# A change to a kernel

A Trainium2 kernel in raw Bass. Each change is traced through the code before it is run; then its result is given, and at the end why.

## The inputs

From the reference program:

~~~python
kernel_name = 'mk_xattn_ffn_d1_seqx_r4_1576ee'
_drawn_inputs = setup_inputs
def setup_inputs(seed: int=0):
    np.random.seed(seed)
    _w = jnp.asarray
    def _rec_inputs():
        import jax
        import jax.numpy as jnp
        _rk = jax.random.key(seed)
        x = 7.22e-05 + 1 * jax.random.normal(jax.random.fold_in(_rk, 1), (32, 128, 512), jnp.float32)
        _lenS = 128 - jax.random.randint(jax.random.fold_in(_rk, 7), (32,), 0, max(1, 128 // 4) + 1, jnp.int32)
        _lenS2 = 128 - jax.random.randint(jax.random.fold_in(_rk, 8), (32,), 0, max(1, 128 // 4) + 1, jnp.int32)
        _ctx_2048P = jax.random.normal(jax.random.fold_in(_rk, 11), (32, 16, 512), jnp.float32)
        _ctx_2048c = jax.random.dirichlet(jax.random.fold_in(_rk, 511), 0.3 * jnp.ones((16,), jnp.float32), (32, 128))
        _ctx_2048t = jnp.einsum('bsk,bkd->bsd', _ctx_2048c, _ctx_2048P)
        _ctx_2048t = _ctx_2048t * jax.lax.rsqrt(jnp.mean(jnp.square(_ctx_2048t)) + 1e-12) * 0.953939
        ctx_2048 = 4.13588e-05 + 0.999923 * (_ctx_2048t + 0.3 * jax.random.normal(jax.random.fold_in(_rk, 611), (32, 128, 512), jnp.float32))
        return (x, ctx_2048)
    x, ctx_2048 = _rec_inputs()
    def _L0_xattn_setup():
        import jax, jax.numpy as jnp
        import numpy as np
        N_HEAD = 8
        key = jax.random.key(seed)
        k1, k2, k3 = jax.random.split(key, 3)
        b, d, m = (4, 256, 512)
        c, n = (256, 512)
        q = jax.random.normal(k1, (b, d, m), dtype=jnp.float32)
        k = jax.random.normal(k2, (d // d * b, d, n), dtype=jnp.float32).reshape(b, d, n)
        v = jax.random.normal(k3, (b, c, n), dtype=jnp.float32)
        return {'q': q, 'k': k, 'v': v}
    _L0_xattn_all = _L0_xattn_setup()
    _L0_xattn_in = {k: v for k, v in _L0_xattn_all.items() if k in ()}
    del _L0_xattn_all
    def _L0_ffn_setup():
        import jax, jax.numpy as jnp
        import numpy as np
        DIM = 512
        HIDDEN = 2048
        NUM_EXPERTS = 2
        BATCH, SEQ = (4, 256)
        key = jax.random.key(seed)
        k1, k2, k3, k4 = jax.random.split(key, 4)
        x = jax.random.normal(k1, (BATCH, SEQ, DIM), dtype=jnp.float32)
        w_router = jax.random.normal(k2, (NUM_EXPERTS, DIM), dtype=jnp.float32) * (1.0 / np.sqrt(DIM))
        w_fc = jax.random.normal(k3, (NUM_EXPERTS, HIDDEN, DIM), dtype=jnp.float32) * (1.0 / np.sqrt(DIM))
        w_proj = jax.random.normal(k4, (NUM_EXPERTS, DIM, HIDDEN), dtype=jnp.float32) * (1.0 / np.sqrt(HIDDEN))
        return {'x': x, 'w_router': w_router, 'w_fc': w_fc, 'w_proj': w_proj}
    _L0_ffn_all = _L0_ffn_setup()
    _L0_ffn_in = {k: v for k, v in _L0_ffn_all.items() if k in ('w_router', 'w_fc', 'w_proj')}
    del _L0_ffn_all
    return {'x': x, 'ctx_2048': ctx_2048, 'L0_ffn_w_router': _L0_ffn_in['w_router'], 'L0_ffn_w_fc': _L0_ffn_in['w_fc'], 'L0_ffn_w_proj': _L0_ffn_in['w_proj']}
def setup_inputs(seed=0):
    import zlib
    import numpy as np
    out = dict(_drawn_inputs(seed))
    spreads = {}
    factors = {}
    for name, (base, spread) in spreads.items():
        noise = np.random.default_rng([zlib.crc32(name.encode()), seed]).standard_normal(out[name].shape)
        drawn = base * np.exp(spread * noise) if base else spread * noise
        out[name] = jnp.asarray(drawn.astype(out[name].dtype))
    for name, factor in factors.items():
        out[name] = (out[name] * factor).astype(out[name].dtype)
    return out
~~~

## The kernel

This version passes the check below. Parts that the changes do not touch are left out, as marked.

~~~python
from contextlib import ExitStack
import concourse.bass as bass
from concourse import mybir
ALU = mybir.AluOpType
ACT = mybir.ActivationFunctionType
AX = mybir.AxisListType
F32 = mybir.dt.float32
BF16 = mybir.dt.bfloat16
I32 = mybir.dt.int32
F32R = mybir.dt.float32r
P = 128
def wait(eng, sem, value):
    if not isinstance(value, int) or value > 0:
        eng.wait_ge(sem, value)
def build_program(nc, x, ctx, w_router, w_fc, w_proj, out):
    NB, D, M = x.shape
    H = 8
    DH = D // H
    NCH = M // P
    GH = 4
    NG = H // GH
    NQ = NG * NCH
    NE, HID, _ = w_fc.shape
    NTOK = NB * D
    CAP = NTOK + P
    NT = CAP // P
    KC = M // P
    HH = HID // 2
    HS = HH // 512
    HC = HH // P
    HI, LO = 0, 1
    ROW = M + 4
    LEAD = 4
    SPLIT = 6
    KR = SPLIT * DH
    EPS = 1e-5
    SCALE = 1.0 / float(DH) ** 0.5
    RING = 3
    K_PART = [0, 1, 0, 1, 2, 0]
    Q_PART = [0, 0, 1, 1, 0, 2]
    assert D == P and M == 512 and NQ == H and NB == NE * HID // P
    sorted_rows = nc.dram_tensor("sorted_rows", (CAP, ROW), F32, kind="Internal").ap()
    partial = nc.dram_tensor("partial", (CAP, M), F32, kind="Internal").ap()
    up_t = nc.dram_tensor("up_t", (2, P, NE, 2, KC, HH), F32, kind="Internal").ap()
    down_t = nc.dram_tensor("down_t", (2, P, NE, 2, HC, M), F32, kind="Internal").ap()
# ... lines 46 to 49 left out
    def wfc_block(n):
        return wfc_rows[(n // 8) % 2 * (HID // P) + n // 16 * HC + n % 8]
    def wpr_block(n):
        return wpr_rows[n // 4, :, bass.ds((n % 4) * 512, 512)]
    with ExitStack() as outer:
        def sem(name):
            return outer.enter_context(nc.semaphore(name))
        def psum(name, shape):
            return outer.enter_context(nc.psum_tensor(name, shape, F32))
        def keep(name, shape, dt):
            return outer.enter_context(nc.sbuf_tensor(name, shape, dt))
# ... lines 61 to 70 left out
        def sb(name, shape, dt):
            return inner.enter_context(nc.sbuf_tensor(name, shape, dt))
        kst = sb("kst", [P, RING, H, M], BF16)
        qst = sb("qst", [P, RING, H, M], BF16)
        probs = sb("probs", [P, 4, GH, M], F32)
# ... lines 76 to 122 left out
        def sb2(name, shape, dt):
            return second.enter_context(nc.sbuf_tensor(name, shape, dt))
# ... lines 125 to 145 left out
        const_a, const_ready = sem("const_a"), sem("const_ready")
        v_const = sem("v_const")
        wdiff_ready = sem("wdiff_ready")
        k1_done, krest_done, k2_done, k3_done = (sem(n) for n in ("k1_done", "krest_done", "k2_done", "k3_done"))
        q1_done, qrest_done, q2_done, q3_done = (sem(n) for n in ("q1_done", "qrest_done", "q2_done", "q3_done"))
# ... lines 151 to 172 left out
        down_loaded = [sem("down_loaded0"), sem("down_loaded1"), sem("down_loaded2")]
        rows_loaded, part_loaded, part_stored = sem("rows_loaded"), sem("part_loaded"), sem("part_stored")
        f_hi_done, a_hi_done = sem("f_hi_done"), sem("a_hi_done")
        f_ln_done, f_t, f_t_moved = sem("f_ln_done"), sem("f_t"), sem("f_t_moved")
# ... lines 177 to 183 left out
        def has(b):
            return not isinstance(b, int) or 0 <= b < NB
        def iterations(eng, emit):
            for it in range(-3, 2):
                emit(it)
            with eng.Fori(2, NB - 4) as it:
                emit(it)
            for it in range(NB - 4, NB + 1):
                emit(it)
        def score_head(it, s):
            return (it + 1, s + LEAD) if s < H - LEAD else (it + 2, s + LEAD - H)
        MORE = NCH
        V_ORDER = [(s, j) for s in range(NQ) for j in range(NCH + (s in (0, 2, 4, 6)))]
        A_ORDER = [(s, j) for s in range(NQ) for j in range(GH + (s in (1, 3, 5, 6)))]
        def quad(it, s):
            return (it, s + 1) if s < NQ - 1 else (it + 1, 0)
        def v_exists(it, s, j):
            return has(score_head(it, s)[0]) if j < MORE else has(it + {0: -1, 2: -1, 4: 1, 6: 0}[s])
        def a_exists(it, s, j):
            return has(quad(it, s)[0]) if j < MORE else has(it + {1: 0, 3: 0, 5: 3, 6: -1}[s])
        def filled(order, exists, it, place):
            if not isinstance(it, int):
                return it * len(order) + (filled(order, exists, 2, place) - 2 * len(order))
            return sum(exists(t, *entry) for t in range(-3, NB + 1) for n, entry in enumerate(order)
                       if (t - it) * len(order) + n < place)
        def v_through(it, s, j):
            return filled(V_ORDER, v_exists, it, V_ORDER.index((s, j)) + 1)
        def a_through(it, s, j):
            return filled(A_ORDER, a_exists, it, A_ORDER.index((s, j)) + 1)
        def v_slot(it, s, j):
            n = V_ORDER.index((s, j))
            return v_bank[n % len(v_bank)], filled(V_ORDER, v_exists, it, n - len(v_bank) + 1)
        def a_slot(it, s, j):
            n = A_ORDER.index((s, j))
            return a_bank[n % len(a_bank)], filled(A_ORDER, a_exists, it, n - len(a_bank) + 1)
        def settled(eng):
            eng.sem_inc(passed, 1)
        block = outer.enter_context(nc.Block())
        @block.sync
        def _(sp):
# ... lines 224 to 227 left out
            def load_inputs(b):
                wait(sp, krest_done, b)
                wait(sp, k1_done, b)
                if not isinstance(b, int) or b > 0:
                    sp.wait_ge(a_read, a_through(b - 4, 5, MORE))
                sp.dma_start(c_in[:, :], ctx_dh[b]).then_inc(c_loaded, 16)
                wait(sp, q_done, b)
                sp.dma_start(x_in[:, :], x_dh[b]).then_inc(x_loaded, 16)
# ... lines 236 to 238 left out
            def step(it):
                if has(it + 2):
                    b = it + 2
                    if not isinstance(b, int) or b >= RING:
                        sp.wait_ge(a_filled, a_through(it - 1, 6, GH - 1))
                        settled(sp)
                    wait(sp, k3_done, b + 1)
                    for n, part in enumerate(K_PART):
                        if part == 0:
                            wait(sp, k1_done, b + 1)
                        if part == 1:
                            wait(sp, k2_done, b + 1)
                        sp.dma_start(kst[n * DH:(n + 1) * DH, b % RING, :, :],
                                     kparts[:, part, :]).then_inc(k_stacked, 16)
                if has(it - 1):
                    if not isinstance(it, int) or it > 1:
                        sp.wait_ge(v_read, v_through(it - 1, 2, MORE))
                    sp.dma_start(x_res[:, :], x[it - 1]).then_inc(res_loaded, 16)
# ... lines 257 to 266 left out
                if has(it + 1):
                    b = it + 1
                    for n, made in ((0, c1_done), (1, c2_done)):
                        sp.wait_ge(made, b + 1)
                        sp.dma_start(qst[KR + n:KR + n + 1, b % RING, :, :],
                                     cparts[:, n, :]).then_inc(c_stacked, 16)
                if has(it):
                    store_weights(it, 1)
                if has(it + 4):
                    load_inputs(it + 4)
                if isinstance(it, int) and NB - 4 <= it < NB:
                    sp.wait_ge(w_stored[0], 32 * it)
                    load_up(0, (it - NB + 4) // 2, it % 2)
            def load_up(p, e, part):
                if e == 1:
                    sp.dma_start(up_sb[:, 1, part, :, :].bitcast(F32),
                                 up_t[p, :, 1, part, :, :]).then_inc(up_loaded, 16)
                    return
                for hs in range(HS):
                    load_up_slice(p, hs, part)
            def load_up_slice(p, hs, part):
                sp.dma_start(up_sb[:, 0, part, :, hs * 512:(hs + 1) * 512].bitcast(F32),
                             up_t[p, :, 0, part, :, hs * 512:(hs + 1) * 512]).then_inc(up_slice_loaded[hs], 16)
            def store_weights(it, w):
                if w == 0:
                    def dst(part):
                        return up_t[it // 16, :, (it // 8) % 2, part, :, bass.ds(it % 8 * P, P)]
                else:
                    def dst(part):
                        return down_t[(it % 4) // 2, :, it // 16, part, bass.ds((it % 2) * 4, 4),
                                      bass.ds((it // 4) % 4 * P, P)]
                sp.wait_ge(w_split[w], it + 1)
                settled(sp)
                sp.dma_start(dst(HI), w_hi[w][:, :, :].bitcast(F32)).then_inc(w_stored[w], 16)
                sp.dma_start(dst(LO), w_lo[w][:, :, :].bitcast(F32)).then_inc(w_stored[w], 16)
                if has(it + 1):
                    block_of = (wfc_block, wpr_block)[w]
                    sp.dma_start(wst[w][:, :], block_of(it + 1)).then_inc(wst_loaded[w], 16)
            iterations(sp, step)
            def load_down(p, e):
                slot = e if p == 0 else 2 - e
                for part in (HI, LO):
                    sp.dma_start(down_sb[:, slot, part, :, :].bitcast(F32),
                                 down_t[p, :, e, part, :, :]).then_inc(down_loaded[slot], 16)
            sp.wait_ge(scalar_left, 1)
            sp.wait_ge(vector_left, 1)
            sp.wait_ge(scattered, 16 * NB)
            sp.wait_ge(padded, 16)
            def load_rows(n):
                if not isinstance(n, int) or n >= 3:
                    sp.wait_ge(y_done, n - 2)
                    settled(sp)
                wait(sp, rows_loaded, 16 * n)
                if not isinstance(n, int):
                    settled(sp)
                sp.dma_start(rows_in[:, n % 3, :],
                             sorted_rows[bass.ds(n % NT * P, P), :]).then_inc(rows_loaded, 16)
            def store_part(n):
                sp.wait_ge(y_done, n + 1)
                settled(sp)
                sp.dma_start(partial[bass.ds(n * P, P), :], y_out[:, :]).then_inc(part_stored, 16)
            def load_part(n):
                sp.wait_ge(part_loaded, 16 * (n - NT)) if not isinstance(n, int) or n > NT else None
                if not isinstance(n, int):
                    settled(sp)
                sp.dma_start(part_in[:, n % 3, :],
                             partial[bass.ds((n - NT) * P, P), :]).then_inc(part_loaded, 16)
            for n in range(3):
                load_rows(n)
            sp.wait_ge(w_stored[1], 32 * NB)
            load_down(0, 0)
            load_down(0, 1)
            load_rows(3)
            store_part(0)
            load_down(1, 0)
            with sp.Fori(4, NT + 1) as n:
                load_rows(n)
                store_part(n - 3)
            sp.wait_ge(h_done, HS * (NT - 1) + 1)
            for part in (HI, LO):
                load_up_slice(1, 0, part)
            load_rows(NT + 1)
            store_part(NT - 2)
            sp.wait_ge(h_done, HS * NT)
            for part in (HI, LO):
                load_up_slice(1, 1, part)
            store_part(NT - 1)
            sp.wait_ge(part_stored, 16 * NT)
            load_part(NT)
            load_part(NT + 1)
            load_rows(NT + 2)
            load_part(NT + 2)
            for part in (HI, LO):
                load_up(1, 1, part)
            load_rows(NT + 3)
            load_part(NT + 3)
            sp.wait_ge(y_psum, HS * NT)
            load_down(1, 1)
            with sp.Fori(NT + 4, 2 * NT) as n:
                load_rows(n)
                load_part(n)
        @block.gpsimd
        def _(pool):
            pool.memset(ident[:, :], 0.0).then_inc(const_a, 1)
            pool.memset(upper[:, :], 1.0).then_inc(const_a, 1)
            pool.memset(ones[:, :], 1.0).then_inc(const_ready, 1)
            pool.memset(neghalf[:, :], -0.5).then_inc(const_ready, 1)
            pool.wait_ge(const_a, 2)
            pool.affine_select(out=ident[:, :], in_=ident[:, :], compare_op=ALU.not_equal, fill=1.0, base=0,
                               pattern=[[-1, P]], channel_multiplier=1).then_inc(const_ready, 1)
            pool.affine_select(out=upper[:, :], in_=upper[:, :], compare_op=ALU.is_gt, fill=0.0, base=0,
                               pattern=[[1, P]], channel_multiplier=-1).then_inc(const_ready, 1)
            pool.iota(ident_i[:, :], pattern=[[0, 1]], base=0, channel_multiplier=1).then_inc(const_ready, 1)
            pool.iota(starts_i[:, :], pattern=[[P, NT]], base=0, channel_multiplier=0).then_inc(const_ready, 1)
            pool.wait_ge(const_ready, 6)
            def power(dst, var, tmp, have, mid, done, b):
                pool.wait_ge(have, b + 1)
                settled(pool)
                pool.tensor_scalar(tmp[:, :], var, EPS, None, ALU.add).then_inc(mid, 1)
                pool.wait_ge(mid, b + 1)
                pool.tensor_tensor(dst, tmp[:, :], neghalf[:, :], ALU.pow).then_inc(done, 1)
            def values(it, b, g):
                wait(pool, pv_done, NQ * (b - 1) + NCH * (g + 1))
                pool.wait_ge(a_read, a_through(it - 1, 5, MORE))
                pool.tensor_copy(vt[:, g * GH:(g + 1) * GH, :, 0:DH],
                                 vt_next[:, b % RING, g * GH:(g + 1) * GH, :, :]).then_inc(v_half[g], 1)
            def split_weights(it, w):
                pool.wait_ge(w_rounded[w], it + 1)
                wait(pool, w_stored[w], 32 * it)
                pool.tensor_tensor(w_lo[w][:, :, :], w_raw[w][:, :, :], w_hi[w][:, :, :].bitcast(F32),
                                   ALU.subtract).then_inc(w_split[w], 1)
            def place(it, b):
                pool.wait_ge(a_read, a_through(it, 6, MORE))
                wait(pool, scattered, 16 * b)
                settled(pool)
                pool.tensor_tensor(ahead[:, :], ranks[:, 0:1], count1[:, :], ALU.add).then_inc(front_done, 1)
                pool.tensor_scalar(back[:, :], token[:, :], -float(CAP - 1), None, ALU.add).then_inc(back_done, 1)
                pool.wait_ge(front_done, 2 * b + 1)
                settled(pool)
                pool.tensor_tensor(front[:, :], token[:, :], ahead[:, :], ALU.subtract).then_inc(front_done, 1)
                pool.wait_ge(back_done, 3 * b + 1)
                settled(pool)
                pool.tensor_tensor(to_back[:, :], back[:, :], to_one[:, :], ALU.mult).then_inc(back_done, 1)
                pool.tensor_copy(row[:, M + 3:M + 4].bitcast(I32), token[:, :]).then_inc(row_done, 1)
                pool.tensor_tensor(row[:, M + 2:M + 3], row[:, M + 2:M + 3], row[:, M + 1:M + 2],
                                   ALU.mult).then_inc(row_done, 1)
                pool.wait_ge(front_done, 2 * b + 2)
                pool.wait_ge(back_done, 3 * b + 2)
                settled(pool)
                pool.tensor_tensor(slot_f[:, :], front[:, :], to_back[:, :], ALU.subtract).then_inc(back_done, 1)
                pool.wait_ge(back_done, 3 * b + 3)
                settled(pool)
                pool.tensor_copy(slot[:, :], slot_f[:, :]).then_inc(slot_done, 1)
                pool.tensor_scalar(token[:, :], token[:, :], float(P), None, ALU.add).then_inc(token_done, 1)
                pool.tensor_tensor(count1[:, :], count1[:, :], ranks[:, 1:2], ALU.add).then_inc(count_done, 1)
            def step(it):
                b = it + 3
                if has(it):
                    values(it, it, 1)
                if has(b):
                    pool.wait_ge(k1_done, b + 1)
                    wait(pool, k2_done, b)
                    pool.tensor_tensor(krest[:, :], c_in[:, :], kparts[:, 0, :], ALU.subtract).then_inc(krest_done, 1)
                    power(rstd1[:, :], mv1[:, 1:2], ve1, mv1_done, ve1_done, rstd1_done, b)
                if has(it - 1):
                    power(row[:, M + 1:M + 2], row[:, M + 1:M + 2], ve2, mv2_done, ve2_done, rstd2_done, it - 1)
                if has(it):
                    split_weights(it, 0)
                if has(b):
                    pool.wait_ge(k2_done, b + 1)
                    pool.wait_ge(krest_done, b + 1)
                    pool.tensor_tensor(kparts[:, 2, :], krest[:, :], kparts[:, 1, :], ALU.subtract).then_inc(k3_done, 1)
                if has(it + 1):
                    pool.wait_ge(v_read, v_through(it, 4, MORE))
                    wait(pool, c_stacked, 32 * (it + 1))
                    settled(pool)
                    pool.tensor_copy(cparts[:, 1, :], crest[:, :]).then_inc(c2_done, 1)
                    values(it, it + 1, 0)
                if has(it):
                    split_weights(it, 1)
                if has(b):
                    pool.wait_ge(q1_done, b + 1)
                    wait(pool, q2_done, b)
                    pool.tensor_tensor(qrest[:, :], qf[:, :], qparts[:, 0, :], ALU.subtract).then_inc(qrest_done, 1)
                    pool.wait_ge(q2_done, b + 1)
                    pool.wait_ge(qrest_done, b + 1)
                    pool.tensor_tensor(qparts[:, 2, :], qrest[:, :], qparts[:, 1, :], ALU.subtract).then_inc(q3_done, 1)
                if has(it - 1):
                    place(it, it - 1)
                    pool.wait_ge(slot_done, it)
                    pool.wait_ge(row_done, 2 * it)
                    settled(pool)
                    pool.indirect_dma_start(
                        out=sorted_rows[:, :], out_offset=bass.IndirectOffsetOnAxis(ap=slot[:, 0:1], axis=0),
                        in_=row[:, :], in_offset=None).then_inc(scattered, 16)
            iterations(pool, step)
            pool.wait_ge(pad_done, 1)
            pool.indirect_dma_start(
                out=sorted_rows[:, :], out_offset=bass.IndirectOffsetOnAxis(ap=pad_slot[:, 0:1], axis=0),
                in_=pad_row[:, :], in_offset=None).then_inc(padded, 16)
            with pool.Fori(NT, 2 * NT) as n:
                pool.wait_ge(y_done, n + 1)
                settled(pool)
                pool.indirect_dma_start(
                    out=out[:, :], out_offset=bass.IndirectOffsetOnAxis(ap=y_token[:, 0:1], axis=0),
                    in_=y_out[:, :], in_offset=None, bounds_check=NTOK - 1, oob_is_err=False).then_inc(y_stored, 16)
            pool.wait_ge(y_stored, 16 * NT)
        @block.scalar
        def _(sc):
            def exps(it, s):
                b, q = quad(it, s)
                if not has(b):
                    return
                for hh in range(GH):
                    sc.wait_ge(a_filled, a_through(it, s, hh))
                    if hh == 0:
                        wait(sc, pv_done, b * NQ + q - 3)
                    nc.scalar.activation(probs[:, q % 4, hh, :], a_slot(it, s, hh)[0][:, :], ACT.Exp,
                                         scale=SCALE).then_inc(a_read, 1)
            def step(it):
                b = it + 3
                for s in range(NQ):
                    if s == 0 and has(it - 1):
                        o_evac(it - 1, 1)
                    if s == 4 and has(it):
                        o_evac(it, 0)
                    exps(it, s)
                    if (s == 1 or s == 3) and has(it):
                        take_weights(it, s)
                    if s == 5 and has(b):
                        sc.wait_ge(a_filled, a_through(it, s, MORE))
                        wait(sc, v_half[1], b - RING + 1)
                        nc.scalar.activation(
                            vt_next[:, b % RING, :, :, :].rearrange("p h c d -> p c h d"),
                            a_slot(it, s, MORE)[0][:, :].rearrange("p (c d h) -> p c h d", c=NCH, h=H),
                            ACT.Copy).then_inc(a_read, 1)
                    if s == 6 and has(it - 1):
                        sc.wait_ge(a_filled, a_through(it, s, MORE))
                        wait(sc, count_done, it - 1)
                        nc.scalar.activation(ranks[:, :], a_slot(it, s, MORE)[0][:, 0:2],
                                             ACT.Copy).then_inc(a_read, 1)
                    if s == 2 and has(b):
                        sc.wait_ge(c_loaded, 16 * (b + 1))
                        wait(sc, k_stacked, 16 * SPLIT * b)
                        nc.scalar.activation(kparts[:, 0, :], c_in[:, :], ACT.Copy).then_inc(k1_done, 1)
                    if (s == 2 or s == 4) and has(it):
                        round_weights(it, s - 1)
                    if s == 4 and has(b):
# ... lines 515 to 523 left out
            def take_weights(it, s):
                w = s // 2
                sc.wait_ge(a_filled, a_through(it, s, MORE))
                wait(sc, w_split[w], it)
                nc.scalar.activation(w_raw[w][:, :, :],
                                     a_slot(it, s, MORE)[0][:, :].rearrange("p (k n) -> p k n", k=NCH),
                                     ACT.Copy).then_inc(a_read, 1)
            def round_weights(it, s):
                w = s // 2
                sc.wait_ge(a_read, a_through(it, s, MORE))
                wait(sc, w_stored[w], 32 * it)
                nc.scalar.activation(w_hi[w][:, :, :], w_raw[w][:, :, :], ACT.Copy).then_inc(w_rounded[w], 1)
            def o_evac(b, g):
                sc.wait_ge(pv_done, NQ * b + NCH * (g + 1))
                if not isinstance(b, int) or b > 0:
                    sc.wait_ge(v_filled, v_through(b, 0, MORE) if g else v_through(b - 1, 6, MORE))
                nc.scalar.activation(o_sb[:, g, :], o_bank[:, :], ACT.Copy).then_inc(o_moved[g], 1)
            iterations(sc, step)
            nc.scalar.activation(left_mark[:, :], neghalf[:, :], ACT.Copy).then_inc(scalar_left, 1)
            sc.wait_ge(vector_left, 1)
            def round_rows(n):
                sc.wait_ge(f_t, n + 1)
                wait(sc, h_done, HS * n)
                nc.scalar.activation(f_lnt[:, HI, :, :], xt_bank[:, :].rearrange("p (k n) -> p k n", k=KC),
                                     ACT.Copy).then_inc(f_hi_done, 1)
            def tile(n, more=True):
                sc.wait_ge(absd_done, n + 1)
                wait(sc, den_done, n)
                nc.scalar.activation(expd[:, :], absd[:, :], ACT.Exp, scale=-1.0).then_inc(expd_done, 1)
                def turned(hs):
                    m = n * HS + hs
                    sc.wait_ge(a_t, m + 1)
                    wait(sc, y_psum, m - 1)
                    nc.scalar.activation(act_t[:, HI, 4 * hs:4 * hs + 4, :],
                                         at_bank[hs % 2][:, :].rearrange("p (k n) -> p k n", k=4),
                                         ACT.Copy).then_inc(a_hi_done, 1)
                def slice_(hs):
                    m = n * HS + hs
                    sc.wait_ge(h_done, m + 1)
                    nc.scalar.activation(half_h[:, hs % 2, :], h_bank[hs % 2][:, :], ACT.Copy,
                                         scale=0.5).then_inc(half_done, 1)
                    if hs == HS - 1 and more:
                        round_rows(n + 1)
                    sc.wait_ge(leaky_done, m + 1)
                    wait(sc, a_t, m - 1)
                    nc.scalar.activation(act[:, hs % 2, :], leaky[:, hs % 2, :], ACT.Square).then_inc(act_done, 1)
                slice_(0)
                turned(0)
                slice_(1)
                turned(1)
            round_rows(0)
            tile(0)
            with sc.Fori(1, 2 * NT - 1) as n:
                tile(n)
            tile(2 * NT - 1, more=False)
        @block.tensor
        def _(pe):
            pe.wait_ge(const_ready, 6)
            def transposed(src, dst, done):
                for k in range(NCH):
                    last = nc.tensor.transpose(dst[:, k * P:(k + 1) * P], src[:, k * P:(k + 1) * P], ident[:, :])
                last.then_inc(done, 1)
            def score(it, s, j):
                b, h = score_head(it, s)
                if h == 0 and j == 0:
                    pe.wait_ge(k_stacked, 16 * SPLIT * (b + 1))
                    pe.wait_ge(q_stacked, 16 * SPLIT * (b + 1))
                bank, before = v_slot(it, s, j)
                wait(pe, v_read, before)
                nc.tensor.matmul(bank[:, :], qst[0:KR, b % RING, h, j * P:(j + 1) * P],
                                 kst[0:KR, b % RING, h, :], start=True, stop=True).then_inc(v_filled, 1)
            def shift(it, s, hh):
                b, q = quad(it, s)
                h, c = (q // NCH) * GH + hh, q % NCH
                if q == 0 and hh == 0:
                    pe.wait_ge(c_stacked, 32 * (b + 1))
                    if isinstance(b, int) and b == 0:
                        pe.wait_ge(v_const, 2)
                bank, before = a_slot(it, s, hh)
                wait(pe, a_read, before)
                nc.tensor.matmul(bank[:, :], kst[0:KR + 2, b % RING, h, c * P:(c + 1) * P],
                                 qst[0:KR + 2, b % RING, h, :], start=True, stop=True).then_inc(a_filled, 1)
            def product(b, q):
                g, c = q // NCH, q % NCH
                pe.wait_ge(a_read, a_through(b, q - 1, GH - 1) if q else a_through(b - 1, NQ - 1, GH - 1))
                if c == 0:
                    pe.wait_ge(v_half[g], b + 1)
                    if g == 0:
                        wait(pe, o_moved[1], b)
                    else:
                        pe.wait_ge(o_moved[0], b + 1)
                for hh in range(GH):
                    last = nc.tensor.matmul(o_bank[32 * hh:32 * hh + 32, :], vt[:, g * GH + hh, c, :],
                                            probs[:, q % 4, hh, :], start=(c == 0), stop=(c == NCH - 1))
                last.then_inc(pv_done, 1)
            def more_for_scalar(it, s):
                if (s, MORE) not in A_ORDER or not a_exists(it, s, MORE):
                    return
                bank, before = a_slot(it, s, MORE)
                if s == 1 or s == 3:
                    pe.wait_ge(wst_loaded[s // 2], 16 * (it + 1))
                    wait(pe, a_read, before)
                    transposed(wst[s // 2], bank, a_filled)
                if s == 5:
                    pe.wait_ge(c_loaded, 16 * (it + 4))
                    wait(pe, a_read, before)
                    transposed(c_in, bank, a_filled)
                if s == 6:
                    pe.wait_ge(one_done, it)
                    wait(pe, a_read, before)
                    nc.tensor.matmul(bank[:, 0:1], upper[:, :], to_one[:, :], start=True, stop=True)
                    nc.tensor.matmul(bank[:, 1:2], ones[:, :], to_one[:, :], start=True,
                                     stop=True).then_inc(a_filled, 1)
            def more_for_vector(it, s):
                if (s, MORE) not in V_ORDER or not v_exists(it, s, MORE):
                    return
                bank, before = v_slot(it, s, MORE)
                wait(pe, v_read, before)
                if s == 0:
                    pe.wait_ge(o_moved[1], it)
                    transposed(o_sb[:, 1, :], bank, v_filled)
                if s == 2:
                    pe.wait_ge(v_read, v_through(it, 0, MORE))
                    for k in range(NCH):
                        last = nc.tensor.transpose(bank[:, k * P:(k + 1) * P], o_norm[:, k, :], ident[:, :])
                    last.then_inc(v_filled, 1)
                if s == 4:
                    pe.wait_ge(v_read, v_through(it, 3, NCH - 1))
                    pe.wait_ge(head_copied, it + 2)
                    nc.tensor.transpose(bank[0:H * NCH, 0:P], maxes[:, :], ident[:, :]).then_inc(v_filled, 1)
                if s == 6:
                    pe.wait_ge(o_moved[0], it + 1)
                    transposed(o_sb[:, 0, :], bank, v_filled)
            def step(it):
                for s in range(NQ):
                    for j in range(NCH):
                        if a_exists(it, s, j):
                            shift(it, s, j)
                        if v_exists(it, s, j):
                            score(it, s, j)
                    more_for_scalar(it, s)
                    if has(it):
                        product(it, s)
                    more_for_vector(it, s)
# ... lines 668 to 671 left out
            def flip(n):
                pe.wait_ge(f_ln_done, n + 1)
                wait(pe, f_t_moved, n)
                transposed(f_ln, xt_bank, f_t)
            PRODUCTS = ((HI, HI), (LO, HI), (HI, LO))
            STEPS = 6
            assert (NT - 3) % STEPS == 0
            def tile(n, p, expert, before=None, ahead=True, more=True):
                def up(hs):
                    m = n * HS + hs
                    wait(pe, leaky_done, m - 1)
                    if first:
                        pe.wait_ge(up_slice_loaded[hs], 32 * (p + 1))
                    for k in range(KC):
                        for a, w in PRODUCTS:
                            last = nc.tensor.matmul(h_bank[hs % 2][:, :], f_lnt[:, a, k, :],
                                                    up_sb[:, expert, w, k, hs * 512:(hs + 1) * 512],
                                                    start=(k == 0 and (a, w) == PRODUCTS[0]),
                                                    stop=(k == KC - 1 and (a, w) == PRODUCTS[-1]))
                    last.then_inc(h_done, 1)
                first = isinstance(n, int) and n % NT == 0
                pe.wait_ge(f_t_moved, n + 1)
                pe.wait_ge(up_loaded, expert * 32 + (32 * p + 1))
                up(0)
                if not first:
                    if before is None:
                        before = expert_of_tile(n - 1)
                    down(n - 1, p, before, range(0, HC // 2))
                turn(n, 0)
                up(1)
                after = expert_of_tile(n + 1) if ahead else None
                if more:
                    flip(n + 1)
                if not first:
                    down(n - 1, p, before, range(HC // 2, HC - 1))
                turn(n, 1)
                if not first:
                    down(n - 1, p, before, range(HC - 1, HC))
                return expert, after
            def expert_of_tile(n):
                return pe.value_load(expert_of[0:1, bass.ds((n + NT) % NT, 1)], min_val=0, max_val=NE - 1)
            def turn(n, hs):
                m = n * HS + hs
                pe.wait_ge(act_done, m + 1)
                wait(pe, a_t_moved, m - 1)
                transposed(act[:, hs % 2, :], at_bank[hs % 2], a_t)
            def down(n, p, expert, chunks):
                if chunks[0] == 0:
                    if isinstance(n, int) and n % NT == 0:
                        pe.wait_ge(down_loaded[2 * p], 32)
                    pe.wait_ge(down_loaded[1], expert * 32 + (32 * p + 1))
                    wait(pe, y_done, n)
                place = expert if p == 0 else expert * -1 + 2
                for k in chunks:
                    if k % (HC // HS) == 0:
# ... lines 727 to 734 left out
            for p in range(2):
# ... lines 736 to 738 left out
                with pe.Fori(p * NT + 2, end - STEPS, STEPS) as n:
                    before, expert = None, expert_of_tile(n)
                    for k in range(STEPS):
                        before, expert = tile(n + k, p, expert, before, ahead=(k < STEPS - 1))
                before, expert = tile(end - 1, p, expert_of_tile(end - 1), ahead=False, more=(p == 0))
                down(end - 1, p, before, range(0, HC // 2))
                down(end - 1, p, before, range(HC // 2, HC))
        @block.vector
        def _(dve):
            nc.vector.memset(vt[:, :, :, DH:2 * DH], 1.0).then_inc(v_const, 1)
            nc.vector.memset(count1[:, :], 0.0).then_inc(count_init, 1)
            nc.vector.memset(pad_row[:, :], 0.0).then_inc(pad_a, 1)
            dve.wait_ge(const_ready, 6)
            nc.vector.tensor_copy(token[:, :], ident_i[:, :]).then_inc(count_init, 1)
            nc.vector.tensor_copy(starts[:, :], starts_i[:, :]).then_inc(table_a, 1)
            dve.wait_ge(wr_loaded, 32)
            nc.vector.tensor_tensor(wdiff[:, :], wdiff[:, :], weighted[:, :], ALU.subtract).then_inc(wdiff_ready, 1)
            dve.wait_ge(count_init, 2)
            dve.wait_ge(wdiff_ready, 1)
            def norm(it, s, b, g):
                dve.wait_ge(v_filled, v_through(it, s, MORE))
                got = v_slot(it, s, MORE)[0][:, :].rearrange("p (j h r) -> p j h r", j=NCH, h=GH)
                nc.vector.reciprocal(rsum[:, :, :], got[:, :, :, DH]).then_inc(rsum_done[g], 1)
                dve.wait_ge(rsum_done[g], b + 1)
                nc.vector.tensor_tensor(
                    o_norm[:, :, g * GH * DH:(g + 1) * GH * DH].rearrange("p j (h r) -> p j h r", h=GH),
                    got[:, :, :, 0:DH], rsum[:, :, :].unsqueeze(3).to_broadcast([P, NCH, GH, DH]),
                    ALU.mult).then_inc(v_read, 1)
            def maximum(it, s, j):
                _, h = score_head(it, s)
                dst = max_head if h < LEAD else maxes
                dve.wait_ge(v_filled, v_through(it, s, j))
                nc.vector.reduce_max(dst[:, h * NCH + j:h * NCH + j + 1], v_slot(it, s, j)[0][:, :],
                                     AX.X).then_inc(v_read, 1)
            def input_stats(b):
                if has(b):
                    dve.wait_ge(x_loaded, 16 * (b + 1))
                    nc.vector.bn_stats(stats1[:, :], x_in[:, :]).then_inc(stats1_done, 1)
            def queries(b):
                if has(b):
                    dve.wait_ge(rstd1_done, b + 1)
                    wait(dve, q1_done, b)
                    wait(dve, qrest_done, b)
                    nc.vector.tensor_scalar(qf[:, :], x_in[:, :], mv1[:, 0:1], rstd1[:, 0:1], ALU.subtract,
                                            ALU.mult).then_inc(q_done, 1)
            def step(it):
                b, r = it + 3, it - 1
                for s in range(NQ):
                    for j in range(NCH):
                        if (s, j) == (0, 0) and has(it + 1):
                            dve.wait_ge(v_read, v_through(it - 1, 7, NCH - 1))
                            nc.vector.tensor_copy(maxes[:, 0:LEAD * NCH], max_head[:, :]).then_inc(head_copied, 1)
                        if (s, j) == (1, 1):
                            input_stats(b)
                        if (s, j) == (5, 2):
                            queries(b)
                            if isinstance(it, int) and it == -3:
                                nc.vector.memset(kst[KR:KR + 2, :, :, :], 1.0).then_inc(v_const, 1)
                        if (s, j) == (1, 2) and has(b):
                            dve.wait_ge(stats1_done, b + 1)
                            wait(dve, ve1_done, b)
                            settled(dve)
                            nc.vector.bn_aggr(mv1[:, :], stats1[:, :]).then_inc(mv1_done, 1)
                        if (s, j) == (3, 1) and has(r):
                            dve.wait_ge(v_read, v_through(it, 2, MORE))
                            nc.vector.bn_stats(stats2[:, :], row[:, 0:M]).then_inc(stats2_done, 1)
                        if (s, j) == (3, 2) and has(r):
                            dve.wait_ge(stats2_done, r + 1)
                            settled(dve)
                            nc.vector.bn_aggr(row[:, M:M + 2], stats2[:, :]).then_inc(mv2_done, 1)
                        if (s, j) == (3, 3) and has(r):
                            dve.wait_ge(mv2_done, r + 1)
                            nc.vector.scalar_tensor_tensor(
                                out=weighted[:, :], in0=row[:, 0:M], scalar=row[:, M:M + 1], in1=wdiff[:, :],
                                op0=ALU.subtract, op1=ALU.mult, accum_out=row[:, M + 2:M + 3]).then_inc(ldiff_done, 1)
                        if (s, j) == (4, 1) and has(r):
                            dve.wait_ge(ldiff_done, r + 1)
                            wait(dve, slot_done, r)
                            nc.vector.tensor_scalar(to_one[:, :], row[:, M + 2:M + 3], 0.0, None,
                                                    ALU.is_gt).then_inc(one_done, 1)
                        if (s, j) == (4, 0) and has(it + 1):
                            dve.wait_ge(head_copied, it + 2)
                        if v_exists(it, s, j):
                            maximum(it, s, j)
                    if s == 0 and has(r):
                        norm(it, s, r, 1)
                    if s == 2 and has(r):
                        dve.wait_ge(v_filled, v_through(it, 2, MORE))
                        dve.wait_ge(res_loaded, 16 * (r + 1))
                        wait(dve, scattered, 16 * r)
                        nc.vector.tensor_tensor(row[:, 0:M], v_slot(it, 2, MORE)[0][:, :], x_res[:, :],
                                                ALU.add).then_inc(v_read, 1)
                    if s == 4 and has(it + 1):
                        shifts(it, it + 1)
                    if s == 6 and has(it):
                        norm(it, s, it, 0)
            def shifts(it, b):
                dve.wait_ge(v_filled, v_through(it, 4, MORE))
                wait(dve, c_stacked, 32 * b)
                top = v_slot(it, 4, MORE)[0][0:H * NCH, 0:P]
                nc.vector.tensor_scalar(cparts[:, 0, :], top, -1.0, None, ALU.mult).then_inc(c1_done, 1)
                dve.wait_ge(c1_done, b + 1)
                nc.vector.scalar_tensor_tensor(out=crest[:, :], in0=top, scalar=-1.0, in1=cparts[:, 0, :],
                                               op0=ALU.mult, op1=ALU.subtract).then_inc(v_read, 1)
            iterations(dve, step)
            dve.wait_ge(pad_a, 1)
            dve.wait_ge(count_done, NB)
            nc.vector.memset(pad_row[:, M + 3:M + 4].bitcast(I32), NTOK).then_inc(pad_a, 1)
            nc.vector.tensor_scalar(pad_f[:, :], count1[:, :], -1.0, float(NTOK), ALU.mult, ALU.add).then_inc(pad_a, 1)
            dve.wait_ge(pad_a, 3)
            nc.vector.tensor_tensor(pad_slot[:, :], pad_f[:, :], ident_i[:, :], ALU.add).then_inc(pad_done, 1)
            dve.wait_ge(table_a, 1)
            nc.vector.tensor_scalar(expert_of[:, :], starts[:, :], pad_f[0:1, 0:1], None, ALU.is_gt).then_inc(table_done, 1)
            dve.wait_ge(padded, 16)
            nc.vector.tensor_copy(left_mark2[:, :], neghalf[:, :]).then_inc(vector_left, 1)
            dve.wait_ge(scalar_left, 1)
            def normalise(i):
# ... lines 856 to 860 left out
                wait(dve, absd_done, i)
                nc.vector.tensor_scalar(negd[:, :], rows_in[:, i % 3, M + 2:M + 3], -1.0, None,
                                        ALU.mult).then_inc(negd_done, 1)
                dve.wait_ge(negd_done, i + 1)
# ... lines 865 to 867 left out
            def take(i):
                dve.wait_ge(f_t, i + 1)
                dve.wait_ge(f_hi_done, i + 1)
                nc.vector.tensor_tensor(f_lnt[:, LO, :, :], xt_bank[:, :].rearrange("p (k n) -> p k n", k=KC),
                                        f_lnt[:, HI, :, :].bitcast(F32), ALU.subtract).then_inc(f_t_moved, 1)
            def leak(i, hs):
                n = i * HS + hs
                dve.wait_ge(half_done, n + 1)
                wait(dve, act_done, n - 1)
                nc.vector.tensor_tensor(leaky[:, hs % 2, :], h_bank[hs % 2][:, :], half_h[:, hs % 2, :],
                                        ALU.max).then_inc(leaky_done, 1)
            def turned(i, hs):
                dve.wait_ge(a_hi_done, i * HS + hs + 1)
                nc.vector.tensor_tensor(act_t[:, LO, 4 * hs:4 * hs + 4, :],
                                        at_bank[hs % 2][:, :].rearrange("p (k n) -> p k n", k=4),
                                        act_t[:, HI, 4 * hs:4 * hs + 4, :].bitcast(F32),
                                        ALU.subtract).then_inc(a_t_moved, 1)
            def weigh(i):
                dve.wait_ge(expd_done, i + 1)
                nc.vector.tensor_scalar(den[:, :], expd[:, :], 1.0, None, ALU.add).then_inc(den_done, 1)
                dve.wait_ge(den_done, i + 1)
                nc.vector.reciprocal(top_w[:, :], den[:, :]).then_inc(top_done, 1)
            def sum_up(i, second):
                dve.wait_ge(y_psum, (i + 1) * HS)
                dve.wait_ge(top_done, i + 1)
                if not second or (isinstance(i, int) and i == NT):
                    wait(dve, part_stored, 16 * i)
                else:
                    dve.wait_ge(y_stored, 16 * (i - NT))
                so_far = rows_in[:, i % 3, 0:M]
                if second:
                    dve.wait_ge(part_loaded, 16 * (i - NT + 1))
                    so_far = part_in[:, i % 3, :]
                nc.vector.scalar_tensor_tensor(out=y_out[:, :], in0=y_bank[:, :], scalar=top_w[:, 0:1],
                                               in1=so_far, op0=ALU.mult, op1=ALU.add).then_inc(y_summed, 1)
                nc.vector.tensor_copy(y_token[:, :], rows_in[:, i % 3, M + 3:M + 4].bitcast(I32)).then_inc(y_done, 1)
            def tile(i, second, more=True):
                leak(i, 0)
                if more:
                    normalise(i + 1)
                turned(i, 0)
                leak(i, 1)
                if more:
                    take(i + 1)
                if not isinstance(i, int) or i % NT:
                    sum_up(i - 1, second)
                weigh(i)
                turned(i, 1)
# ... lines 916 to 925 left out
_INS = ["x", "ctx_2048", "L0_ffn_w_router", "L0_ffn_w_fc", "L0_ffn_w_proj"]
def kernel(**inputs):
# ... lines 928 to 933 left out
    for name in _INS:
        a = np.ascontiguousarray(inputs[name])
        arrays[f"in_{name}"] = a
        args.append(nc.dram_tensor(f"in_{name}", a.shape, _mybir.dt.from_np(a.dtype), kind="ExternalInput").ap())
    batches, rows, feats = inputs["x"].shape
    out = nc.dram_tensor("out", (batches * rows, feats), _mybir.dt.float32, kind="ExternalOutput").ap()
# ... lines 940 to 943 left out
~~~

## The check

Each version is built for the chip and then run in the instruction-level simulator with its race detector on. The run must end, and the outputs must be finite and agree with the reference within bounds. A version can fail by a data race, a semaphore race, a deadlock, NaN or inf, wrong values, a read of memory that it has not written, or a refusal by the build. The simulator fills memory that was never written with NaN and refuses most reads of bytes that still belong to an earlier tile.

## Change 1, to the kernel above

~~~diff
--- before.py
+++ after.py
@@ -451,6 +451,8 @@
                     pool.wait_ge(q2_done, b + 1)
                     pool.wait_ge(qrest_done, b + 1)
                     pool.tensor_tensor(qparts[:, 2, :], qrest[:, :], qparts[:, 1, :], ALU.subtract).then_inc(q3_done, 1)
+                if isinstance(it, int) and it == -3:
+                    pool.memset(kst[KR:KR + 2, 2, :, :], 1.0).then_inc(v_const, 1)
                 if has(it - 1):
                     place(it, it - 1)
                     pool.wait_ge(slot_done, it)
@@ -598,7 +600,7 @@
                 if q == 0 and hh == 0:
                     pe.wait_ge(c_stacked, 32 * (b + 1))
                     if isinstance(b, int) and b == 0:
-                        pe.wait_ge(v_const, 2)
+                        pe.wait_ge(v_const, 3)
                 bank, before = a_slot(it, s, hh)
                 wait(pe, a_read, before)
                 nc.tensor.matmul(bank[:, :], kst[0:KR + 2, b % RING, h, c * P:(c + 1) * P],
@@ -793,7 +795,7 @@
                         if (s, j) == (5, 2):
                             queries(b)
                             if isinstance(it, int) and it == -3:
-                                nc.vector.memset(kst[KR:KR + 2, :, :, :], 1.0).then_inc(v_const, 1)
+                                nc.vector.memset(kst[KR:KR + 2, 0:2, :, :], 1.0).then_inc(v_const, 1)
                         if (s, j) == (1, 2) and has(b):
                             dve.wait_ge(stats1_done, b + 1)
                             wait(dve, ve1_done, b)
~~~

### Trace

1. The diff, hunk by hunk.
- Hunk 1 (Pool, `step`, `it == -3`): adds `pool.memset(kst[KR:KR + 2, 2, :, :], 1.0)`, +1 on `v_const`. It touches ring slot 2 of `kst` (bf16, SBUF).
- Hunk 2 (PE, `shift`, b = 0, q = 0, hh = 0): the wait on `v_const` goes from 2 to 3.
- Hunk 3 (DVE, `it == -3`, (s, j) = (5, 2)): the memset narrows from all ring slots to `0:2`, still +1 on `v_const`.

2. Numbers. D = 128 and H = 8 give DH = 16 and KR = 6 × 16 = 96. Both memsets cover partitions 96 and 97. One ring slot is H × M = 4096 bf16 elements, 8192 bytes per partition. DVE now writes bytes 0 to 16383 and Pool writes bytes 16384 to 24575. Together they cover slots 0, 1 and 2 with no gap and no overlap. No buffer is added.

3. Is the new operand legal for Pool? `kst` comes from `sb(...)`, so it lies in SBUF. The Trainium skill, "GPSIMD Engine Reference", lists `memset` among the common operations, bars only PSUM, and assigns partitions 16k to 16k+15 to core k. Partitions 96 and 97 belong to core 6, and 96 is the start of a quadrant. The offset 16384 is a multiple of the 2-byte element size. The pattern `[2, 8, 512]` is contiguous along the free side, and 1.0 is exact in bf16. The DVE slice `0:2` is also contiguous, with 8192 elements.

4. Does `v_const` reach 3 exactly, and only after every write? The printed increments are:
- `nc.vector.memset(vt[:, :, :, DH:2 * DH], 1.0).then_inc(v_const, 1)`;
- the narrowed DVE memset;
- the new Pool memset.

`iterations` emits `it = -3` once, as an int from `range(-3, 2)`. Inside `Fori(2, NB - 4)`, `isinstance(it, int)` is false. On trips 28 to 32 the test `it == -3` is false. The total is 3. A wait for 2 could now be met by different pairs, but the only printed wait is `pe.wait_ge(v_const, 3)`, which needs all three increments. Parts of `step` and `down` are left out, and nothing is assumed about them. On the printed lines there is no ambiguous wait.

5. When does the wait fall, and who reads the rows? `quad(it, 7)` returns `(it + 1, 0)`, so b = 0, q = 0 arises at it = -1, s = 7, as an int. `score` reads `kst[0:KR, ...]`, partitions 0 to 95 only, and never sees the rows of ones. `shift` reads `kst[0:KR + 2, b % RING, ...]`:
- slot 0 for b = 0, directly after the wait;
- slot 2 first for b = 2, at it = 1, s = 7;
- slot 17 % 3 = 2 for b = 17;
- slot 1 for b = 31.

The b = 0 matmul is held by the wait itself. The Trainium skill, "PSUM — Partial Sum Buffer", states that matmuls start and complete in program order. "TensorE: Matmul & The Clock Gate" warns that LDWEIGHTS can be pulled ahead of in-flight matmuls, and `kst` is the stationary operand here. For b = 2 the load stands behind `pe.wait_ge(c_stacked, 96)`. It also stands behind `wait(pe, a_read, before)`, which is met only after ScalarE has read results of matmuls issued after the `v_const` wait. Slot 2 therefore holds its ones by then.

6. Can the new dependence deadlock? Before the memset at it = -3 (b = 0), Pool waits on `k1_done` 1, `mv1_done` 1, `ve1_done` 1, `k2_done` 1, `krest_done` 1, `q1_done` 1, `q2_done` 1 and `qrest_done` 1.
- PE at it = -2, s = 4 runs `score` for `score_head(-2, 4)` = (0, 0) and waits on `q_stacked` 96 and `k_stacked` 96.
- `K_PART` and `Q_PART` include part 2, written by the Pool subtracts that raise `k3_done` and `q3_done`.
- The `q_stacked` DMAs are in left-out lines. The producers `load_inputs(0)`, ScalarE at s == 2 and DVE `queries(0)` all belong to trip -3 or earlier, well before PE's it = -1, s = 7.
- The memset has no wait of its own, so it issues right after the `q3_done` subtract. No cycle forms.

7. Other writers and neighbours. The SP DMA writes `kst[n * DH:(n + 1) * DH, b % RING]` for n = 0 to 5, partitions 0 to 95, which is disjoint from 96 and 97 on every trip. The Pool instruction before the memset writes `qparts[:, 2, :]`. At it = -3, `has(-4)` is false, so the next Pool work is the `krest` subtract of it = -2. Neither touches `kst`, and the memset reads nothing, so the missing barrier between Q7 cores does not apply. No block is removed and no wait is lost. Any later reuse of these bytes follows PE's reads, which follow the wait.

8. Forecast. No fault was found: coverage is complete, the writers are disjoint, and the count matches. The riskiest new access is the `shift` matmul reading `kst[96:98, 2]`, now written by Pool. It is closed by `pe.wait_ge(v_const, 3)`, which needs the Pool increment. The version should pass.

Verdict before the run: it passes the check (chance of passing: 90 in 100).

### Result

The version failed with a data race.

~~~text
RaceCondition: Serialization hazard (Pool instruction with Q7 core 6 writing SBUF partitions 96-111 then Pool instruction with Q7 core 0 writing SBUF partitions 96-111): the earlier instruction is Pool instruction #19 and engine Pool is only synchronized with Pool instructions through #18 when the current instruction issues; two Q7 cores both reading, or both writing, the same 16 SBUF partitions at the same time can corrupt data and hang the Pool engine (seen on trn2 hardware). Make the Pool engine wait for the earlier instruction's completion before it issues the current one.
Earlier instruction:
I-748 :  PL TensorTensor wait:S[qrest_done]>=1 out=[dt.bfloat16@qparts_set+1024:[[1536, 128], [1, 512]]] in=[dt.float32@qrest_set:[[512, 128], [1, 512]], dt.bfloat16@qparts_set+512:[[1536, 128], [1, 512]]] op=AluOpType.subtract  update:S[q3_done]++1
Current instruction:
I-749 :  PL Memset out=[dt.bfloat16@kst_set+1187840:[[12288, 2], [1, 4096]]] mode=Const constant=16256  update:S[v_const]++1
~~~

## Trying a fix

Instruction #19, I-748, is the `qparts[:, 2, :]` subtract at `it == -3`. It spans 128 partitions, so core 6 writes 96-111. I-749 is the new `pool.memset(kst[KR:KR + 2, 2, :, :], 1.0)`. Q7 cores are counted from the operand's start partition, KR = 96, so core 0 serves it, not core 6 as step 3 says. Step 7 looks only for shared bytes, but two cores writing the same 16 partitions are enough. Pool is synchronized only through #18 and nothing waits on `q3_done`. The other side has the same slip: at `it == -2` the `krest` subtract brings core 6 back to 96-111 with no wait for the memset. A repair that keeps this Pool memset in its place must supply both completions. Waits beside the one-time memset do so without touching later trips; `v_const` reaches 3 only with its increment.

~~~diff
--- before.py
+++ after.py
@@ -453,5 +453,7 @@
                     pool.tensor_tensor(qparts[:, 2, :], qrest[:, :], qparts[:, 1, :], ALU.subtract).then_inc(q3_done, 1)
                 if isinstance(it, int) and it == -3:
+                    pool.wait_ge(q3_done, 1)
                     pool.memset(kst[KR:KR + 2, 2, :, :], 1.0).then_inc(v_const, 1)
+                    pool.wait_ge(v_const, 3)
                 if has(it - 1):
                     place(it, it - 1)
~~~

The `q3_done` wait orders I-748 before the memset, and the `v_const` wait orders the memset before the `krest` subtract. Waiting for 3 leaves no increment ambiguous. The new risk is a deadlock through the two DVE increments. The later one follows `queries(0)`, which needs `rstd1_done` at 1, raised by Pool earlier in the same trip, so no cycle shows on the printed lines. The count for PE stays 3. A pass is likely. Chance of passing: 92 in 100.

The patched version passed the check.

The pass confirms the two waits together; neither was tested alone, and the patched version was not run on a chip. It cures the fault and keeps the split memset. Pool's own wait for 3 also waits for both DVE memsets, which is more order than the pair of Pool instructions needs. The Pool memset itself may still run beside the DVE one. "Nothing waits on `q3_done`" holds only for printed lines; left-out lines may wait on it. The Pool block is printed whole, and in change 1 no line of it waits on `q3_done`.

## Why change 1 failed

Two Q7 cores must not both write, or both read, the same 16 partitions without a wait for the earlier instruction's completion or an explicit drain, even in different tensors. The rule comes from the message, which reports corruption and hangs on trn2 for such pairs. Before the change VectorE wrote all the rows of ones, so no Pool instruction starting at `KR` stood between the two subtracts. The failing version was not run on a chip.

The trace in hindsight. Step 3 went wrong with "Partitions 96 and 97 belong to core 6". It applied the ownership map for start partition 0 to an instruction that starts at partition 96.

Step 7 looked at the right neighbours, the subtract before and the `krest` subtract after, but closed on "the memset reads nothing, so the missing barrier between Q7 cores does not apply". That assumed a stale read is the only hazard between cores and that different tensors suffice.

Step 6 held the deciding fact, "The memset has no wait of its own", but used it only against deadlock. The pair with the later `krest` subtract follows from the code by the same rule; no run reported it, and the patched version waits there too.

The numbers in steps 2, 4 and 5 hold. Step 8 called the `shift` matmul's read the riskiest new access, while the fault lies in the memset's own write, which `pe.wait_ge(v_const, 3)` does not order behind the earlier Pool write.

To carry over. When a change adds a Pool instruction whose operand starts at a different partition from those of the Pool instructions around it, check the Pool instructions before and after it for access to the same 16-partition group, whatever the tensor, and look for a Pool wait that covers the earlier one's completion, or an explicit drain. Disjoint bytes do not close that question.
